# A change to a kernel

A Trainium2 kernel in raw Bass. Each change is traced through the code before it is run; then its result is given, and at the end why.

## The inputs

From the reference program:

~~~python
kernel_name = 'mk_seq_preln_d1_jaxref_r8_92be91'
_drawn_inputs = setup_inputs
def setup_inputs(seed: int=0):
    np.random.seed(seed)
    _w = jnp.asarray
    def _L0_attn_setup():
        import jax, jax.numpy as jnp
        import numpy as np
        B, L, D = (2, 256, 256)
        H, HK = (32, 8)
        HD = D // H
        W = 128
        key = jax.random.key(seed)
        ks = jax.random.split(key, 5)
        s = 1.0 / np.sqrt(D).astype(np.float32)
        return {'x': jax.random.normal(ks[0], (B, L, D), jnp.float32), 'wq': jax.random.normal(ks[1], (D, D), jnp.float32) * s, 'wk': jax.random.normal(ks[2], (D, HK * HD), jnp.float32) * s, 'wv': jax.random.normal(ks[3], (D, HK * HD), jnp.float32) * s, 'wo': jax.random.normal(ks[4], (D, D), jnp.float32) * s}
    _L0_attn_in = _L0_attn_setup()
    def _L0_ffn_setup():
        import jax, jax.numpy as jnp
        import numpy as np
        E, TOPK, H, I, NSH = (8, 2, 256, 640, 2)
        B, S = (2, 128)
        key = jax.random.key(seed)
        ks = jax.random.split(key, 8)
        sc = 0.02
        return {'x': jax.random.normal(ks[0], (B, S, H), dtype=jnp.float32), 'w_router': jax.random.normal(ks[1], (E, H), dtype=jnp.float32), 'wg': jax.random.normal(ks[2], (E, I, H), dtype=jnp.float32) * sc, 'wu': jax.random.normal(ks[3], (E, I, H), dtype=jnp.float32) * sc, 'wd': jax.random.normal(ks[4], (E, H, I), dtype=jnp.float32) * sc, 'sg': jax.random.normal(ks[5], (NSH, I, H), dtype=jnp.float32) * sc, 'su': jax.random.normal(ks[6], (NSH, I, H), dtype=jnp.float32) * sc, 'sd': jax.random.normal(ks[7], (NSH, H, I), dtype=jnp.float32) * sc}
    _L0_ffn_in = _L0_ffn_setup()
    _d = {'L0_attn_x': _L0_attn_in['x'], 'L0_attn_wq': _L0_attn_in['wq'], 'L0_attn_wk': _L0_attn_in['wk'], 'L0_attn_wv': _L0_attn_in['wv'], 'L0_attn_wo': _L0_attn_in['wo'], 'L0_ffn_w_router': _L0_ffn_in['w_router'], 'L0_ffn_wg': _L0_ffn_in['wg'], 'L0_ffn_wu': _L0_ffn_in['wu'], 'L0_ffn_wd': _L0_ffn_in['wd'], 'L0_ffn_sg': _L0_ffn_in['sg'], 'L0_ffn_su': _L0_ffn_in['su'], 'L0_ffn_sd': _L0_ffn_in['sd']}
    _x0 = _d['L0_attn_x']
    _d['L0_attn_x'] = jax.random.normal(jax.random.fold_in(jax.random.key(seed), 1), (2, 1024, 256), dtype=_x0.dtype)
    del _x0
    return _d
def setup_inputs(seed=0):
    import zlib
    import numpy as np
    out = dict(_drawn_inputs(seed))
    spreads = {}
    factors = {'L0_ffn_w_router': 3.41, 'L0_ffn_wg': 2.991, 'L0_ffn_wu': 2.963, 'L0_ffn_wd': 2.961}
    for name, (base, spread) in spreads.items():
        noise = np.random.default_rng([zlib.crc32(name.encode()), seed]).standard_normal(out[name].shape)
        drawn = base * np.exp(spread * noise) if base else spread * noise
        out[name] = jnp.asarray(drawn.astype(out[name].dtype))
    for name, factor in factors.items():
        out[name] = (out[name] * factor).astype(out[name].dtype)
    return out
~~~

## The kernel

This version passes the check below. Parts that the changes do not touch are left out, as marked.

~~~python
from contextlib import ExitStack
import numpy as np
import concourse.bass as bass
from concourse import mybir
P = 128
B, L, D = 2, 1024, 256
T = B * L
NT = T // P
H, KV, HD = 32, 8, 8
REP = H // KV
BAND = 128
E, TOPK, I, NSH = 8, 2, 640, 2
KD = D // P
KI = I // P
# ... lines 15 to 17 left out
NG = B * KV
# ... lines 19 to 21 left out
SCALE = 1.0 / float(np.sqrt(np.float32(HD)))
# ... lines 23 to 25 left out
ROWS = PARTS * PARTS * HD
SHIFT_ROWS = 2
PARTNERS = (3, 2, 2)
PAIR_ROWS = HD * sum(PARTNERS)
HALF = P // 2
assert PAIR_ROWS + SHIFT_ROWS <= HALF
NTILE = TOPK * T // P + E
NSLOT = NTILE * P
BLOCKS, BW = KD + 1, 2 * I
assert KI * D == BW
WSLOTS = 4
# ... lines 37 to 44 left out
I32 = mybir.dt.int32
U32 = mybir.dt.uint32
ds = bass.ds
QC, KT = L // 512, L // P
FIRST = 1
QP, QW = L // (2 * P), 2 * P
RING = 12
BUFS = 3
# ... lines 53 to 117 stand in the diff
    return [c for c, x in TURN.items() if step == x + after]
EXP_STEP, RANK_STEP, TABLE_STEPS = 23, 27, (35, 37)
def build(nc, x, wq, wk, wv, wo, wr, wexp, wsh, out):
    q_scr = nc.dram_tensor("q_scr", [PARTS, NG, HD, REP * L], BF16).ap()
    k_scr = nc.dram_tensor("k_scr", [PARTS, NG * HD, L], BF16).ap()
    shift_scr = nc.dram_tensor("shift_scr", [NG, SHIFT_ROWS, REP * KT, P], BF16).ap()
    w_scr = nc.dram_tensor("w_scr", [E * BLOCKS, P, 2, BW], F32).ap()
    o_scr = nc.dram_tensor("o_scr", [QC, NG, REP, 2 * HD, CT], F32).ap()
    xn_scr = nc.dram_tensor("xn_scr", [T + P, D], F32).ap()
    ctx = ExitStack()
    with ctx:
        def sb(name, shape, dt=F32):
            return ctx.enter_context(nc.sbuf_tensor(name, shape, dt))[tuple(slice(None) for _ in shape)]
        def sem(name):
            return ctx.enter_context(nc.semaphore(name))
# ... lines 133 to 155 left out
        tile_need = sb("tile_need", [P, NTILE], I32)
        tile_after = sb("tile_after", [P, NTILE], I32)
        tile_first = sb("tile_first", [P, NTILE])
        adds_before = sb("adds_before", [P, NTILE])
        last_pairs = sb("last_pairs", [P, 1], I32)
        tile_end = sb("tile_end", [P, E], I32)
        steps = sb("steps", [P, NTILE])
        tile_starts = sb("tile_starts", [P, NTILE + 1])
        prio = sb("prio", [P, NT, E])
        selb = sb("selb", [P, NT, E], BF16)
# ... lines 166 to 173 stand in the diff
        fence = sb("fence", [P, 2 * WSLOT + ARENA])
        start = nc.sbuf_base - 4 * (2 * WSLOT + ARENA)
        def at(name, shape, dt, word):
            return nc.alloc_sbuf_tensor_at(name, shape, dt, offset=start + 4 * word)[tuple(slice(None) for _ in shape)]
        wr_all = at("wr_all", [P, WSLOTS, BLOCKS, 2, BW], F32R, 0)
        arena = at("arena", [P, ARENA], F32, 2 * WSLOT)
        X2, HSH = 2 * WSLOT, 2 * WSLOT + 2 * KD * T
        HR = 3
        x2T = at("x2T", [P, 2, KD, T], F32R, 2 * WSLOT + X2)
        hsh = at("hsh", [P, HR, 2, CT], F32R, 2 * WSLOT + HSH)
        w_staged = wr_all[:, 1, 1:3]
# ... lines 185 to 191 left out
        prob = carve(RING * REP * QW).rearrange("p (c h q) -> p c h q", c=RING, h=REP)
# ... lines 193 to 227 left out
        raw = at("raw", [P, 2, BW], F32, 2 * WSLOT + top[0])
# ... lines 229 to 233 left out
        qst = carve(2 * REP // 2 * L // 2).bitcast(BF16).rearrange("p (s h q) -> p s h q", s=2, h=REP // 2)
        kst = carve(2 * L // 2).bitcast(BF16).rearrange("p (s k) -> p s k", s=2)
# ... lines 236 to 257 left out
        ps = ctx.enter_context(nc.psum_tensor("ps", [P, 8, 512], F32))[:, :, :]
        w_in, const = sem("w_in"), sem("const")
        dve_step, pool_step = sem("dve_step"), sem("pool_step")
        a_xn, a_tp, a_xT, a_proj, a_v, a_vsb = (sem(n) for n in ("a_xn", "a_tp", "a_xT", "a_proj", "a_v", "a_vsb"))
        a_p0, a_rem, a_p1, a_p2 = (sem(n) for n in ("a_p0", "a_rem", "a_p1", "a_p2"))
        qk_stored = [sem("qk_stored0"), sem("qk_stored1")]
        shift_stored = sem("shift_stored")
        m_in, m_scores, m_free, m_t, m_shift = (sem(n) for n in ("m_in", "m_scores", "m_free", "m_t", "m_shift"))
# ... lines 266 to 271 stand in the diff
        c_xT, c_xTc, c_lg, c_lsb = (sem(n) for n in ("c_xT", "c_xTc", "c_lg", "c_lsb"))
        r_exp, r_sel, r_rank, r_hot, r_table, r_tiles, r_index = (sem(n) for n in (
            "r_exp", "r_sel", "r_rank", "r_hot", "r_table", "r_tiles", "r_index"))
        w_raw, w_stored = [sem("w_raw0"), sem("w_raw1")], [sem("w_stored0"), sem("w_stored1")]
        w_hi, w_split, w_ready = sem("w_hi"), sem("w_split"), sem("w_ready")
        w_loaded = [sem(f"w_loaded{n}") for n in range(WSLOTS)]
        c_xlo, s_hi, s_split, e_xlo, e_hThi, r_pos, r_pos_hot, r_place = (sem(n) for n in (
            "c_xlo", "s_hi", "s_split", "e_xlo", "e_hThi", "r_pos", "r_pos_hot", "r_place"))
        s_gu, s_act, s_hid, s_down, s_out = (sem(n) for n in ("s_gu", "s_act", "s_hid", "s_down", "s_out"))
        e_in = [sem("e_in0"), sem("e_in1")]
        e_tx, e_xT, e_gu, e_act, e_hid, e_th, e_hT, e_mm, e_y = (sem(n) for n in (
            "e_tx", "e_xT", "e_gu", "e_act", "e_hid", "e_th", "e_hT", "e_mm", "e_y"))
        row_out = [sem(f"row_out{c}") for c in range(NC)]
        e_added = [sem("e_added0"), sem("e_added1")]
        y_free, now_ix = sem("y_free"), sem("now_ix")
        shift_low, shift_high = sem("shift_low"), sem("shift_high")
        apart = sem("apart")
        ln_var, ln_sd = sem("ln_var"), sem("ln_sd")
        first_const, zero_ready, ident_ready, vaug_ready = sem("first_const"), sem("zero_ready"), sem("ident_ready"), sem("vaug_ready")
        x_in = [sem(f"x_in{c}") for c in range(NC)]
        a_sq, a_norm, u_norm, u_top, u_root, u_row, u_bias, u_flag = (sem(n) for n in (
            "a_sq", "a_norm", "u_norm", "u_top", "u_root", "u_row", "u_bias", "u_flag"))
        u_shift, u_step, a_normax = sem("u_shift"), sem("u_step"), sem("a_normax")
        band_ready = sem("band_ready")
# ... lines 296 to 304 left out
        def wait_apart(eng, what, value):
            eng.wait_ge(what, value)
            eng.sem_inc(apart, 1)
        def layernorm(eng, src, dst, base, n0, xn_done, round_):
# ... lines 309 to 322 left out
            for t in range(TPC):
                last = nc.vector.tensor_scalar(dst(t), src(t), meanvar[:, t, 0:1], rstd[:, t:t + 1],
# ... lines 325 to 340 left out
        def store_parts(eng, c):
            b, qc = divmod(c, QC)
            for m in range(3):
                eng.wait_ge(a_p2, c * 3 + m + 1)
                r0, r = (b * (H * HD) + m * P, P) if m < 2 else (b * (KV * HD), KV * HD)
# ... lines 346 to 348 left out
        def _(sp):
# ... lines 350 to 371 left out
            def load_stack(n, s):
                for half in range(2):
                    x0, r0 = half * (REP // 2 * L), half * HALF + SHIFT_ROWS
# ... lines 375 to 391 left out
            def load_shift(n, s):
                for half in range(2):
                    r0, n0 = half * HALF, half * (REP // 2 * KT)
# ... lines 395 to 398 left out
            with sp.If(sp.value_load(flag[0:1, 0:1], min_val=0, max_val=1) > 0):
                for qc in range(QC):
                    sp.wait_ge(qk_stored[qc], B * QK_STORE + FIRST)
                with sp.Fori(0, NG) as n:
                    sp.wait_ge(m_scores, n * (REP * KT) + FIRST)
# ... lines 404 to 407 left out
                sp.wait_ge(shift_stored, 32 + 16 * NG + FIRST)
                sp.wait_ge(m_scores, NG * REP * KT + FIRST)
# ... lines 410 to 420 left out
                             shift_fill).then_inc(shift_stored, 16)
                sp.wait_ge(shift_stored, 48 + FIRST)
            def load_pair(n, s):
                load_stack(n, s)
                load_shift(n, s)
            def store_acc(n, qc):
                sp.wait_ge(acc_free, n * QC + (2 + qc + 1))
# ... lines 428 to 461 stand in the diff
            with sp.Fori(0, LOOPED) as it:
                for s in range(2):
                    group_io(it * 2 + s, s, True, True, True)
            for n in range(2 * LOOPED, NG - 1):
                group_io(n, n % 2, n < SPLIT_PAIRS, n + 1 < NG - 1, n + 2 < NG)
            def load_sums(c):
                b, qc = divmod(c, QC)
                for k in range(KD):
                    for part, dst in ((0, numer), (1, denom)):
# ... lines 471 to 473 left out
            sp.wait_ge(o_stored[0], 16 * REP * KV + FIRST)
            load_sums(0)
            group_io(NG - 1, 1, False, False, False)
            for c in range(1, NC):
                b, qc = divmod(c, QC)
                sp.wait_ge(o_stored[qc], 16 * REP * KV * (b + 1) + FIRST)
                sp.wait_ge(c_proj, c * 2 + FIRST)
                load_sums(c)
            sp.wait_ge(p_free, (NG + 1) * UNITS)
            for qc in range(QC):
                sp.wait_ge(o_stored[qc], 16 * REP * NG + FIRST)
            for p in range(2):
                sp.wait_ge(w_stored[p], 16 * SPLIT_PAIRS + FIRST)
# ... lines 487 to 510 left out
            for e in range(WSLOTS, E):
                tiles = sp.value_load(tile_end[0:1, e - WSLOTS:e - WSLOTS + 1], min_val=0, max_val=NTILE)
# ... lines 513 to 518 left out
        def _(pool):
            n = [0]
            def step(ins):
                n[0] += 1
                ins.then_inc(pool_step, 1)
                pool.wait_ge(pool_step, n[0])
# ... lines 525 to 558 left out
            nc.gpsimd.iota(prio[:, :, :], [[0, NT], [-1, E]], base=E, channel_multiplier=0,
                           allow_small_or_imprecise_dtypes=True).then_inc(const, 1)
            pool.wait_ge(a_xn, 2)
            step(nc.gpsimd.memset(vaug[:, :, :, :], 0.0))
            nc.gpsimd.memset(vaug[:, :, :, HD:2 * HD], 1.0).then_inc(vaug_ready, 1)
            wide = (2 * KT - 1) * P
            step(nc.gpsimd.memset(bandmask[:, :], MASKED))
            step(nc.gpsimd.affine_select(out=bandmask[:, :], in_=bandmask[:, :], compare_op=ALU.is_gt, fill=0.0,
                                         base=(KT - 1) * P, pattern=[[-1, wide]], channel_multiplier=1))
# ... lines 568 to 599 stand in the diff
            with pool.Fori(0, NG) as n_:
                for a in range(QP):
                    mask_pair(n_, a)
            def stage(dst, src, n):
                nc.gpsimd.tensor_copy(dst, src).then_inc(now_ix, 1)
                wait_apart(pool, now_ix, n)
            def gather(j, p, n):
                need = pool.value_load(tile_need[0:1, ds(j, 1)], min_val=1, max_val=E)
# ... lines 608 to 612 left out
            def add(j, i, p, n):
                pool.wait_ge(e_y, j + 1 + FIRST)
                stage(now_to[:, p:p + 1], slot_to[:, ds(j, 1)], n)
                after = pool.value_load(tile_after[0:1, ds(j, 1)], min_val=16, max_val=16 * (NTILE // 2 + 1))
                wait_apart(pool, e_added[1 - p], after)
# ... lines 618 to 644 left out
        def _(act):
# ... lines 646 to 653 left out
            def first_parts(c):
                qc = c % QC
                act.wait_ge(qk_stored[qc], c // QC * QK_STORE + FIRST)
                for m in range(3):
                    r = P if m < 2 else KV * HD
                    act.wait_ge(a_proj, c * 3 + m + 1)
                    nc.scalar.copy(parts[0:r, qc, m, 0, :], ps[0:r, 2 + m, :]).then_inc(a_p0, 1)
                    act.wait_ge(a_p0, c * 3 + m + 1)
                    nc.scalar.activation(squares[0:r, qc, m, :], parts[0:r, qc, m, 0, :], ACT.Square).then_inc(a_sq, 1)
                    act.wait_ge(a_rem, c * 3 + m + 1)
                    nc.scalar.copy(parts[0:r, qc, m, 1, :], rem[0:r, qc, m, :]).then_inc(a_p1, 1)
# ... lines 665 to 677 left out
            store_parts(act, NC - 1)
            act.wait_ge(u_top, 1)
            nc.scalar.activation(norm_row[0:1, 3:4], norm_row[0:1, 2:3], ACT.Sqrt).then_inc(u_root, 1)
            act.wait_ge(const, N_CONST)
            nc.scalar.activation(exp_of_one[0:1, :], ones_row[0:1, 0:1], ACT.Exp)
            act.wait_ge(u_shift, 1)
# ... lines 684 to 713 stand in the diff
                    nc.scalar.copy(x2T[:, 0, k, ds(c * CT, CT)], ps[:, 6 + k, :]).then_inc(c_xT, 1)
                act.dma_start(xn_scr[ds(c * CT, CT), :].rearrange("(t p) d -> p t d", p=P), xnc).then_inc(c_kept, 16)
            def shared(c):
                for q in range(STEPS):
                    step = c * STEPS + q
                    act.wait_ge(s_gu, step + 1)
# ... lines 720 to 727 left out
                    if step == EXP_STEP:
                        act.wait_ge(c_lsb, NC + FIRST)
                        nc.scalar.activation(rt[:, 0, :, :], logits[:, :, :], ACT.Exp, scale=-1.0).then_inc(r_exp, 1)
# ... lines 731 to 760 left out
        def _(dve):
# ... lines 762 to 771 left out
            def last_parts(c):
                b, qc = divmod(c, QC)
# ... lines 774 to 814 left out
            for s in range(2):
                nc.vector.tensor_copy(qst[0:1, s, :, :].rearrange("p h q -> p (h q)"),
                                      ps[0:1, 7, 128:129].to_broadcast([1, REP // 2 * L])).then_inc(shift_low, 1)
            dve.wait_ge(shift_high, 2)
            nc.vector.tensor_copy(shift_fill, ps[:, 7, 128:129].to_broadcast([P, 512])).then_inc(u_bias, 1)
            base = NC * A_DVE
            dve.wait_ge(u_flag, 2)
            with dve.If(dve.value_load(flag[0:1, 0:1], min_val=0, max_val=1) > 0):
                dve.wait_ge(band_ready, 1)
                with dve.Fori(0, NG) as g:
                    for q in range(REP * KT):
                        wait_apart(dve, m_scores, g * (REP * KT) + (q + 1) + FIRST)
# ... lines 827 to 833 left out
                    nc.vector.tensor_scalar(shift[0:REP * KT, 0, :], ps[0:REP * KT, 7, 0:P], -1.0, None, ALU.mult) \
                        .then_inc(m_step, 1)
                    dve.wait_ge(m_step, g + 1)
                    nc.vector.scalar_tensor_tensor(out=shift[0:REP * KT, 1, :], in0=ps[0:REP * KT, 7, 0:P], scalar=-1.0,
                                                   in1=shift[0:REP * KT, 0, :], op0=ALU.mult, op1=ALU.subtract) \
                        .then_inc(m_shift, 1)
            def stage_values(g, s):
# ... lines 841 to 869 stand in the diff
                wait_apart(dve, w_stored[p], n * 16 + FIRST if stored is None else stored)
                nc.vector.tensor_copy(hi, raw[:, p, :]).then_inc(w_hi, 1)
                dve.wait_ge(w_hi, n * 2 + (p + 1))
                nc.vector.tensor_tensor(lo, raw[:, p, :], hi.bitcast(F32), ALU.subtract).then_inc(w_split, 1)
            SPLIT_PAIRS = E * BLOCKS // 2
            def shared_place(n, p):
                j, block = divmod(n * 2 + p - E * BLOCKS, BLOCKS)
                return wr_all[:, j, block, 0, :], wr_all[:, j, block, 1, :]
            def split_part(n, p):
                if isinstance(n, int) and n >= SPLIT_PAIRS:
# ... lines 880 to 908 stand in the diff
            INVERT = 4
            def invert(c, i):
                if i == 0:
                    dve.wait_ge(c_in, c * 64 + 64)
                n = CT // INVERT
                nc.vector.reciprocal(denom[:, :, i * n:(i + 1) * n], denom[:, :, i * n:(i + 1) * n]).then_inc(dve_step, 1)
# ... lines 915 to 929 left out
            def xT_copy(c):
                dve.wait_ge(c_tp, c + 1)
                dve.wait_ge(c_xT, c * KD + KD)
                nc.vector.tensor_tensor(x2T[:, 1, :, ds(c * CT, CT)], ps[:, 6:8, :],
                                        x2T[:, 0, :, ds(c * CT, CT)].bitcast(F32), ALU.subtract).then_inc(c_xlo, 1)
# ... lines 935 to 990 left out
            score, eq, first, second, s2, sel, pre = (rt[:, i] for i in range(1, 8))
# ... lines 992 to 1181 left out
        def _(pe):
            def transpose_x(c):
                pe.wait_ge(a_xn, c + 1)
                for k in range(KD):
                    for t in range(TPC):
                        last = nc.tensor.transpose(ps[:, k, t * P:(t + 1) * P], xn1[:, c % 2, t, k * P:(k + 1) * P],
# ... lines 1188 to 1197 left out
            for c in range(NC):
                pe.wait_ge(a_xT, c * KD + KD)
                for m in range(3):
# ... lines 1201 to 1203 left out
                    for k in range(KD):
                        last = nc.tensor.matmul(ps[0:r, 2 + m, :], w[:, k, :], x1T[:, c % 2, k, :],
# ... lines 1206 to 1210 left out
                for t in range(TPC):
                    for k in range(KD):
                        last = nc.tensor.matmul(ps[:, 5, t * 64:(t + 1) * 64], x1T[:, c % 2, k, t * P:(t + 1) * P],
# ... lines 1214 to 1217 left out
                for m in range(3):
                    last = nc.tensor.matmul(ps[32 * m:32 * m + 32, 6, :], headsum[:, m // 2, :],
                                            squares[:, c % QC, m, :], start=True, stop=True)
                last.then_inc(a_norm, 1)
# ... lines 1222 to 1228 left out
            with pe.If(pe.value_load(flag[0:1, 0:1], min_val=0, max_val=1) > 0):
                pe.wait_ge(u_bias, 1)
                with pe.Fori(0, NG) as n:
                    pe.wait_ge(m_in, n * STACK_IN + STACK_IN)
                    for h in range(REP):
                        for qt in range(KT):
                            q = h * KT + qt
                            pe.wait_ge(m_free, n * (REP * KT) + (q + 1))
                            for half in range(2):
                                last = nc.tensor.matmul(ps[:, 2 * (q % 2) + half, :], gqst[0:ROWS, h, qt * P:(qt + 1) * P],
                                                        gkst[0:ROWS, half * 512:(half + 1) * 512], start=True, stop=True)
                            last.then_inc(m_scores, 1)
                    pe.wait_ge(m_free, n * (REP * KT) + (REP * KT + 2))
# ... lines 1242 to 1309 stand in the diff
                pe.wait_ge(c_lsb, c + FIRST)
                for t in range(TPC):
                    if c == 0 and t == TPC // 2:
                        pe.wait_ge(acc_free, 2 + NG * QC)
                    for k in range(KD):
                        last = nc.tensor.matmul(ps[:, 6 + t // 2, t % 2 * D:(t % 2 + 1) * D],
                                                numer[:, k, t * P:(t + 1) * P], wo_sb[:, k, :],
                                                start=(k == 0), stop=(k == KD - 1))
                    if t % 2:
                        last.then_inc(c_proj, 1)
            def transpose_rows(c):
                pe.wait_ge(c_xn, c + 1)
                for k in range(KD):
                    for t in range(TPC):
                        last = nc.tensor.transpose(ps[:, 6 + k, t * P:(t + 1) * P], xnc[:, t, k * P:(k + 1) * P],
                                                   ident[:, :])
                last.then_inc(c_tp, 1)
            def router(c):
                pe.wait_ge(c_xTc, c + 1)
                for t in range(TPC):
                    for k in range(KD):
                        last = nc.tensor.matmul(ps[:, 6, t * E:(t + 1) * E], xTc[:, k, t * P:(t + 1) * P],
                                                wr_sb[:, k, :], start=(k == 0), stop=(k == KD - 1))
                last.then_inc(c_lg, 1)
# ... lines 1334 to 1338 left out
            def slot_products(k):
# ... lines 1340 to 1343 left out
                for t in range(NT):
                    last = nc.tensor.matmul(ps[:, 6, 0:2 * NTILE], pos_hot[k][:, t, :],
# ... lines 1346 to 1348 left out
            def shared_up(c, q):
                pe.wait_ge(s_hid, c * STEPS + max(q - 1, 0) + FIRST)
                for half in range(2):
                    o = half * I + (q % KI) * P
                    for w, v in UP_PRODUCTS:
                        if q == 0 and half == 0 and v:
                            pe.wait_ge(c_xlo, c + 1)
                        for k in range(KD):
                            last = nc.tensor.matmul(ps[:, 2 * (q % 2) + half, :], wr_all[:, q // KI, k, w, o:o + P],
# ... lines 1358 to 1360 left out
            def shared_down(c, q):
# ... lines 1362 to 1365 left out
                for t in range(TPC):
                    for w, v in PRODUCTS:
                        last = nc.tensor.matmul(ps[:, 4 + t // 2, t % 2 * D:(t % 2 + 1) * D],
# ... lines 1369 to 1376 left out
            def routed_xT(j, p, half):
                pe.wait_ge(e_in[p], half * 16 + 16)
                pe.wait_ge(e_xlo, j + FIRST)
                for k in range(KD):
                    last = nc.tensor.transpose(ps[:, 7, k * P:(k + 1) * P], xsb[:, p, k * P:(k + 1) * P], ident[:, :])
# ... lines 1382 to 1390 left out
            def routed_up(p, slot, pieces):
                for n0, n in pieces:
                    for k in range(KD):
                        for w, v in PRODUCTS:
                            last = nc.tensor.matmul(ps[:, n0 // 512, 0:n], xsT[:, p, v, k, :],
# ... lines 1396 to 1472 left out
def kernel(**inputs):
# ... lines 1474 to 1493 left out
    args = [nc.dram_tensor(k, v.shape, mybir.dt.from_np(v.dtype), kind="ExternalInput").ap() for k, v in arrays.items()]
    args.append(nc.dram_tensor("out", (T + P, D), F32, kind="ExternalOutput").ap())
# ... lines 1496 to 1498 left out
~~~

## The check

Each version is built for the chip and then run in the instruction-level simulator with its race detector on. The run must end, and the outputs must be finite and agree with the reference within bounds. A version can fail by a data race, a semaphore race, a deadlock, NaN or inf, wrong values, a read of memory that it has not written, or a refusal by the build. The simulator fills memory that was never written with NaN and refuses most reads of bytes that still belong to an earlier tile. The race detector takes semaphore waits and drains, with what follows from them, as order. Queue order serves between TensorE's matmuls and transposes, except in the row-tile case below; on another engine it does not order a compute instruction's write after an earlier compute instruction's read, whatever the distance. It also counts as data races, when nothing orders them, two engines on one PSUM bank and 32-partition quadrant, reads included; two matmuls from different row tiles of one tiling mode into one bank and quadrant; and two Pool instructions in which different Q7 cores both read or both write the same 16 partitions, the cores being counted from each operand's start partition. A wait on an engine's compute instruction covers its earlier compute instructions. Most reads of SBUF or PSUM bytes last written under another tensor's name are refused, padding included.

## Change 1, to the kernel above

~~~diff
--- before.py
+++ after.py
@@ -53,65 +53,100 @@
 LAG = 3
 def slot_of(e):
     return (e + 2) % WSLOTS
-def tiles_of(a):
-    masked = [2 * a, 2 * a - 1 if a else 2, 2 * a + 1]
-    return masked + [kt for kt in range(KT) if kt not in masked]
-UNIT = [(a, kt) for a in range(QP) for kt in tiles_of(a)]
+PLAIN, MIXED, MERGED = "plain", "mixed", "merged"
+BELOW, SOURCE, OWN = range(3)
+def plain_of(a):
+    return [kt for kt in range(KT) if kt not in (2 * a - 1, 2 * a, 2 * a + 1)]
+def unit(a, kt):
+    return a * KT + kt
+UNIT = [(a, kt) for a in range(QP) for kt in range(KT)]
 UNITS = len(UNIT)
+def below_of(a):
+    return unit(a, 2 * a - 1)
 def source_of(a):
-    return a * KT
-def below_of(a):
-    return a * KT + 1
+    return unit(a, 2 * a)
 def own_of(a):
-    return a * KT + 2
-SOURCES = [source_of(a) for a in range(1, QP)]
-EXP_NO = {k: i for i, k in enumerate(k for k in range(UNITS) if k not in SOURCES)}
-NEXP = len(EXP_NO)
-BY_BANK = [own_of(0)] + [below_of(a) for a in range(1, QP)]
-MERGED = {own_of(0): 2}
-for _a in range(1, QP):
-    MERGED[below_of(_a)], MERGED[own_of(_a)] = 3 * _a + 1, 3 * _a + 2
-NMERGE = max(MERGED.values())
+    return unit(a, 2 * a + 1)
+MIXED_AT, MERGED_AT = (8, 13, 17, 22), (7, 12, 18, 23)
+X_BANK = (7, 7, 7, 6)
+def exponentials():
+    plain = iter([(PLAIN, a, kt) for a in range(QP) for kt in plain_of(a)])
+    special = {j: (kind, a, None) for kind, where in ((MIXED, MIXED_AT), (MERGED, MERGED_AT)) for a, j in enumerate(where)}
+    return [special[j] if j in special else next(plain) for j in range(len(special) + sum(len(plain_of(a)) for a in range(QP)))]
+EXPS = exponentials()
+NEXP = len(EXPS)
+TURNS = (((3, 4), ((3, 4, 1), (3, 5, 1), (0, 3))),
+         ((5, 7, (0, 0)), ((0, 2),)),
+         ((6, (0, 1), 8), ((0, 4), (0, 5), (0, 6))),
+         ((9, (1, 0), 10, 12), ((0, 7),)),
+         ((11, (1, 1)), ((1, 0), (1, 4), (1, 5))),
+         ((13, (2, 0), 14, 15), ((1, 6), (0, 0), (0, 1))),
+         ((16, 18), ((1, 2),)),
+         ((17, (2, 1), 19), ((1, 7), (1, 1), (1, 3), (2, 0))),
+         ((20, 21, (3, 0), 23), ((2, 1),)),
+         ((22, (3, 1)), ((2, 2), (2, 4))),
+         ((24, 25), ((2, 7), (2, 5), (2, 6))),
+         ((26, 27), ((2, 3), (3, 0), (3, 1))),
+         ((28, NEXP, NEXP + 1), ((3, 2), (3, 3), (3, 7), (3, 6))),
+         ((NEXP + 2,), ()))
+AHEAD = 3
+def issue_order():
+    order = [e for products, _ in TURNS for e in products if isinstance(e, int)]
+    order = [e - NEXP for e in order if e >= NEXP] + [e for e in order if e < NEXP]
+    assert sorted(order) == list(range(NEXP)) and order[0:AHEAD] == list(range(AHEAD))
+    return order
+ISSUE = issue_order()
+ISSUE_NO = {e: i for i, e in enumerate(ISSUE)}
 def buffers():
-    buf, turn = [], [0, 1, 2]
-    for k in range(UNITS):
-        if k % KT == 3 and k // KT in (1, 3):
-            i, j = (k - 3) % BUFS, (k - 2) % BUFS
-            turn[i], turn[j] = turn[j], turn[i]
-        buf.append(turn[k % BUFS])
+    buf = {}
+    for i, e in enumerate(ISSUE):
+        buf[e] = i if i < BUFS else buf[i - BUFS]
+    assert [buf[NEXP - BUFS + i] for i in range(BUFS)] == list(range(BUFS))
     return buf
 BUF = buffers()
-SLOT = [k % RING for k in range(UNITS)]
-def tenant_before(k, place):
+def slot_of_unit(k):
+    a, kt = UNIT[k]
+    if kt in plain_of(a):
+        return 6 + plain_of(a).index(kt)
+    return 3 * (a % 2) + (kt - 2 * a + 1)
+SLOT = [slot_of_unit(k) for k in range(UNITS)]
+def exps_of(k):
+    a, kt = UNIT[k]
+    if kt in plain_of(a):
+        return EXPS.index((PLAIN, a, kt))
+    return max(MERGED_AT[a], MIXED_AT[a])
+def slots_written(e):
+    kind, a, kt = EXPS[e]
+    if kind == PLAIN:
+        return [unit(a, kt)]
+    if a == 0:
+        return [source_of(0), own_of(0)] if kind == MERGED else [own_of(0)]
+    return [below_of(a), own_of(a)]
+def tenant_before(k):
     for v in range(k - 1, -1, -1):
-        if place[v] == place[k]:
+        if SLOT[v] == SLOT[k]:
             return 0, v
     for v in range(UNITS - 1, -1, -1):
-        if place[v] == place[k]:
+        if SLOT[v] == SLOT[k]:
             return 1, v
 def value_order():
-    order, at = [], [[] for _ in range(UNITS)]
-    for a in range(QP):
-        x = a * KT
-        for j, units in ((x + 3, (x + 1, x + 3)), (x + 6, (x,)), (x + 7, (x + 2, x + 4)), (x + 9, (x + 5, x + 6)), (x + 11, (x + 7,))):
-            order += units
-            back, j = divmod(j, UNITS)
-            for u in units:
-                if j == 3 and back:
-                    at[j].insert(0, (back, u))
-                else:
-                    at[j].append((back, u))
-    for j in range(UNITS):
-        at[j].sort(key=lambda v: (-v[0], order.index(v[1])))
-    return {k: i for i, k in enumerate(order)}, at
-VALUE_NO, VALUES_AT = value_order()
+    order = [v for back in range(2) for _, values in TURNS for v in values if len(v) == 2 + back]
+    order = [unit(*v[0:2]) for v in order]
+    assert sorted(order) == list(range(UNITS))
+    return {k: i for i, k in enumerate(order)}
+VALUE_NO = value_order()
+FIRST_VALUE = [min(VALUE_NO[k] for k in range(UNITS) if UNIT[k][0] // 2 == qc) for qc in range(QC)]
+LAST_VALUE = [max(VALUE_NO[k] for k in range(UNITS) if UNIT[k][0] // 2 == qc) for qc in range(QC)]
 MASK_OPS = 3 + 4 * (QP - 1)
+NMERGE = 2 * QP
 def masks_before(k):
     a, kt = UNIT[k]
     m = 3 + 4 * (a - 1)
+    if kt in plain_of(a):
+        return None
     if a == 0:
-        return {0: 2, 1: 3}.get(kt)
-    return {below_of(a): m + 2, source_of(a): m + 3, own_of(a): m + 4}.get(k)
+        return {source_of(0): 2, own_of(0): 3}[k]
+    return {below_of(a): m + 2, source_of(a): m + 3, own_of(a): m + 4}[k]
 STEPS = NSH * KI
 TURN = {1: -1, 2: 6, 3: 13}
 def turned(step, after):
@@ -166,8 +201,7 @@
         before = sb("before", [P, P], BF16)
         onesb = sb("onesb", [P, P], BF16)
         exp_of_one = sb("exp_of_one", [P, 1])
-        keep_own = sb("keep_own", [P, P])
-        keep_below = sb("keep_below", [P, P])
+        keep = sb("keep", [P, 2, P])
         WEXP = BLOCKS * BW
         WSLOT = 2 * WEXP
         ARENA = 29952
@@ -266,6 +300,7 @@
         m_step = sem("m_step")
         st_in = [sem("st_in0"), sem("st_in1")]
         s_ready, s_free, masked, p_free, acc_free = (sem(n) for n in ("s_ready", "s_free", "masked", "p_free", "acc_free"))
+        x_ready = sem("x_ready")
         v_staged, merged, keep_ready = sem("v_staged"), sem("merged"), sem("keep_ready")
         o_stored = [sem("o_stored0"), sem("o_stored1")]
         c_in, c_oT, c_proj, c_xn, c_kept, c_tp = (sem(n) for n in ("c_in", "c_oT", "c_proj", "c_xn", "c_kept", "c_tp"))
@@ -428,34 +463,34 @@
                 for h in range(REP):
                     sp.dma_start(o_scr[qc, ds(n, 1), h, :, :].rearrange("o r t -> (o r) t"),
                                  osb[32 * h:32 * h + 2 * HD, qc, :]).then_inc(o_stored[qc], 16)
-            def load_raw(n, blocks, first):
+            def load_raw(n, p, blocks, first):
+                sp.wait_ge(w_split, n * 2 + (p + 1))
+                sp.dma_start(raw[:, p, :], blocks[ds(n * 2 + (p - first), 1)].rearrange("o p n -> (o p) n")) \
+                    .then_inc(w_raw[p], 16)
+            def store_split(n, p):
+                sp.wait_ge(w_split, n * 2 + (p + 3))
+                sp.dma_start(w_scr[ds(n * 2 + p, 1)].rearrange("o p w n -> (o p) (w n)"),
+                             w_staged[:, p].rearrange("p w n -> p (w n)").bitcast(F32)).then_inc(w_stored[p], 16)
+            SPLIT_PAIRS = E * BLOCKS // 2
+            def load_next(n, p):
+                if isinstance(n, int) and n >= SPLIT_PAIRS:
+                    load_raw(n, p, wsh, E * BLOCKS)
+                else:
+                    load_raw(n, p, wexp, 0)
+            def group_io(n, s, split, following, more):
+                store_acc(n, 0)
                 for p in range(2):
-                    sp.wait_ge(w_split, n * 2 + (p + 1))
-                    sp.dma_start(raw[:, p, :], blocks[ds(n * 2 + (p - first), 1)].rearrange("o p n -> (o p) n")) \
-                        .then_inc(w_raw[p], 16)
-            def store_split(n):
-                for p in range(2):
-                    sp.wait_ge(w_split, n * 2 + (p + 3))
-                    sp.dma_start(w_scr[ds(n * 2 + p, 1)].rearrange("o p w n -> (o p) (w n)"),
-                                 w_staged[:, p].rearrange("p w n -> p (w n)").bitcast(F32)).then_inc(w_stored[p], 16)
-            SPLIT_PAIRS = E * BLOCKS // 2
-            def load_next(n):
-                if isinstance(n, int) and n >= SPLIT_PAIRS:
-                    load_raw(n, wsh, E * BLOCKS)
-                else:
-                    load_raw(n, wexp, 0)
-            def group_io(n, s, split, following, more):
-                if split:
-                    store_split(n)
-                if following:
-                    load_next(n + 1)
-                store_acc(n, 0)
+                    if split:
+                        store_split(n, p)
+                    if following:
+                        load_next(n + 1, p)
                 if more:
-                    sp.wait_ge(s_ready, n * UNITS + UNITS)
+                    sp.wait_ge(s_ready, n * NEXP + NEXP)
                     load_pair(n + 2, s)
                 store_acc(n, 1)
             sp.wait_ge(band_ready, 1)
-            load_next(0)
+            for p in range(2):
+                load_next(0, p)
             for qc in range(QC):
                 sp.wait_ge(qk_stored[qc], B * QK_STORE + FIRST)
             LOOPED = SPLIT_PAIRS // 2 - 1
@@ -568,32 +603,30 @@
             nc.gpsimd.affine_select(out=bandmask[:, :], in_=bandmask[:, :], compare_op=ALU.is_ge, fill=0.0,
                                     base=BAND - (KT - 1) * P, pattern=[[1, wide]], channel_multiplier=-1) \
                 .then_inc(band_ready, 1)
-            for keep, own in ((keep_own, True), (keep_below, False)):
-                step(nc.gpsimd.memset(keep[:, :], 1.0))
-                nc.gpsimd.affine_select(out=keep[:, :], in_=keep[:, :], compare_op=ALU.is_ge if own else ALU.is_gt, fill=0.0,
+            for side, own in enumerate((True, False)):
+                step(nc.gpsimd.memset(keep[:, side, :], 1.0))
+                nc.gpsimd.affine_select(out=keep[:, side, :], in_=keep[:, side, :], compare_op=ALU.is_ge if own else ALU.is_gt, fill=0.0,
                                         base=0, pattern=[[-1 if own else 1, P]], channel_multiplier=1 if own else -1) \
                     .then_inc(keep_ready, 1)
             def keep_part(dst, src, own):
                 nc.gpsimd.affine_select(
                     out=dst, in_=src, compare_op=ALU.is_ge if own else ALU.is_gt, fill=0.0, base=0,
                     pattern=[[0, REP], [-1 if own else 1, P]], channel_multiplier=1 if own else -1).then_inc(masked, 1)
-            def exp_done(n, k):
-                wait_apart(pool, s_free, n * NEXP + (BUFS + EXP_NO[k] + 1))
+            def exp_done(n, e):
+                wait_apart(pool, s_free, n * NEXP + (BUFS + e + 1))
             def mask_pair(n, a):
                 left, right = slice(0, P), slice(P, QW)
                 both, own = prob[:, SLOT[source_of(a)]], prob[:, SLOT[own_of(a)]]
+                exp_done(n, MERGED_AT[a])
                 if a == 0:
-                    exp_done(n, source_of(a))
                     keep_part(both[:, :, left], both[:, :, left], True)
                 else:
                     below = prob[:, SLOT[below_of(a)]]
-                    back, v = tenant_before(source_of(a), SLOT)
-                    pool.wait_ge(p_free, n * UNITS + (UNITS * (1 - back) + VALUE_NO[v] + 1))
-                    exp_done(n, below_of(a))
+                    back, v = tenant_before(source_of(a))
+                    wait_apart(pool, p_free, n * UNITS + (UNITS * (1 - back) + VALUE_NO[v] + 1))
                     keep_part(both[:, :, left], below[:, :, left], True)
                     wait_apart(pool, masked, n * MASK_OPS + (3 + 4 * (a - 1) + 1))
                     keep_part(below[:, :, left], below[:, :, left], False)
-                exp_done(n, own_of(a))
                 keep_part(both[:, :, right], own[:, :, right], False)
                 wait_apart(pool, masked, n * MASK_OPS + (3 + 4 * (a - 1) + 3 if a else 2))
                 keep_part(own[:, :, right], own[:, :, right], True)
@@ -684,30 +717,37 @@
             for s in range(2):
                 nc.scalar.copy(qst[HALF:HALF + 1, s, :, :].rearrange("p h q -> p (h q)"),
                                ps[HALF:HALF + 1, 7, 128:129].to_broadcast([1, REP // 2 * L])).then_inc(shift_high, 1)
+            def probs_of(k0, side0, k1, side1):
+                first = (SLOT[k0] * REP * 2 + side0) * P
+                apart_by = (SLOT[k1] * REP * 2 + side1) * P - first
+                flat = prob.rearrange("p c h q -> p (c h q)")[:, first:first + 2 * apart_by]
+                return flat.rearrange("p (s x) -> p s x", s=2)[:, :, 0:REP * QW] \
+                    .rearrange("p s (h y) -> p h s y", y=QW)[:, :, :, 0:P]
             act.sem_inc(p_free, UNITS)
             for n in range(NG):
-                for k in EXP_NO:
-                    back, v = tenant_before(k, SLOT)
-                    act.wait_ge(p_free, n * UNITS + (UNITS * (1 - back) + VALUE_NO[v] + 1))
-                    act.wait_ge(s_ready, n * UNITS + (k + 1))
-                    score = ps[:, 2 * BUF[k]:2 * BUF[k] + 2, :]
-                    if k in BY_BANK:
-                        for bank in range(2):
-                            act.wait_ge(merged, n * NMERGE + (MERGED[k] - 1 + bank))
-                            last = nc.scalar.activation(
-                                prob[:, SLOT[k], 2 * bank:2 * bank + 2, :].rearrange("p h q -> p (h q)"), score[:, bank, :],
-                                ACT.Exp, scale=SCALE)
-                        last.then_inc(s_free, 1)
-                        continue
-                    if k in MERGED:
-                        act.wait_ge(merged, n * NMERGE + MERGED[k])
-                    if k == source_of(0):
-                        nc.scalar.activation(prob[:, SLOT[k], :, 0:P],
-                                             score.rearrange("p b (h q) -> p (b h) q", q=QW)[:, :, 0:P], ACT.Exp,
+                for e, (kind, a, kt) in enumerate(EXPS):
+                    for k in slots_written(e):
+                        back, v = tenant_before(k)
+                        act.wait_ge(p_free, n * UNITS + (UNITS * (1 - back) + VALUE_NO[v] + 1))
+                    if kind == MERGED:
+                        act.wait_ge(merged, n * NMERGE + (2 * a + 2))
+                    else:
+                        act.wait_ge(s_ready, n * NEXP + (ISSUE_NO[e] + 1))
+                    score = ps[:, 2 * BUF[e]:2 * BUF[e] + 2, :]
+                    if kind == PLAIN:
+                        nc.scalar.activation(prob[:, SLOT[unit(a, kt)], :, :].rearrange("p h q -> p (h q)"),
+                                             score.rearrange("p b x -> p (b x)"), ACT.Exp, scale=SCALE).then_inc(s_free, 1)
+                    elif kind == MIXED and a == 0:
+                        nc.scalar.activation(prob[:, SLOT[own_of(0)], :, 0:P],
+                                             score.rearrange("p b (h q) -> p (b h) q", q=QW)[:, :, P:QW], ACT.Exp,
                                              scale=SCALE).then_inc(s_free, 1)
                     else:
-                        nc.scalar.activation(prob[:, SLOT[k], :, :].rearrange("p h q -> p (h q)"),
-                                             score.rearrange("p b x -> p (b x)"), ACT.Exp, scale=SCALE).then_inc(s_free, 1)
+                        if kind == MERGED:
+                            halves = probs_of(below_of(a) if a else source_of(0), 0, own_of(a), 1)
+                        else:
+                            halves = probs_of(below_of(a), 1, own_of(a), 0)
+                        nc.scalar.activation(halves, score.rearrange("p b (h s q) -> p (b h) s q", h=2, s=2), ACT.Exp,
+                                             scale=SCALE).then_inc(s_free, 1)
             def x2_out(c):
                 act.wait_ge(c_tp, c + 1)
                 for k in range(KD):
@@ -841,29 +881,17 @@
                 nc.vector.tensor_copy(vst[:, s, :, :], vaug[:, ds(g, 1), :, :].rearrange("p o t c -> p (o t) c")) \
                     .then_inc(v_staged, 1)
             def acc_out(g, qc):
-                dve.wait_ge(p_free, g * UNITS + (UNITS + (qc + 1) * (UNITS // QC)))
+                dve.wait_ge(p_free, g * UNITS + (UNITS + LAST_VALUE[qc] + 1))
                 dve.wait_ge(o_stored[qc], g * (16 * REP) + FIRST)
                 nc.vector.tensor_copy(osb[:, qc, :], ps[:, 6 + qc, :]).then_inc(acc_free, 1)
-            def half_of(k, right, banks):
-                part = slice(P, QW) if right else slice(0, P)
-                return ps[:, 2 * BUF[k] + banks.start:2 * BUF[k] + banks.stop, :] \
-                    .rearrange("p b (h q) -> p (b h) q", q=QW)[:, :, part]
-            def merge(into, source, right, keep, banks):
-                heads = 2 * (banks.stop - banks.start)
-                nc.vector.copy_predicated(half_of(into, right, banks),
-                                          keep[:, :].bitcast(I32).unsqueeze(1).to_broadcast([P, heads, P]),
-                                          half_of(source, right, banks)).then_inc(merged, 1)
-            def merge_first(g):
-                wait_apart(dve, s_free, g * NEXP + (BUFS + EXP_NO[source_of(0)] + 1))
-                wait_apart(dve, s_ready, g * UNITS + (own_of(0) + 1))
+            def merge_pair(g, a):
+                sides = slice(0 if a else 1, 2)
                 for bank in range(2):
-                    merge(own_of(0), source_of(0), True, keep_below, slice(bank, bank + 1))
-            def merge_pair(g, a):
-                wait_apart(dve, s_ready, g * UNITS + (below_of(a) + 1))
-                for bank in range(2):
-                    merge(below_of(a), source_of(a), False, keep_own, slice(bank, bank + 1))
-                wait_apart(dve, s_ready, g * UNITS + (own_of(a) + 1))
-                merge(own_of(a), source_of(a), True, keep_below, slice(0, 2))
+                    wait_apart(dve, x_ready, g * NMERGE + (2 * a + bank + 1))
+                    into = ps[:, 2 * BUF[MERGED_AT[a]] + bank, :].rearrange("p (h s q) -> p h s q", h=2, s=2)[:, :, sides, :]
+                    source = ps[:, X_BANK[a], :].rearrange("p (h s q) -> p h s q", h=2, s=2)[:, :, sides, :]
+                    mask = keep[:, sides, :].bitcast(I32).unsqueeze(1).to_broadcast([P, 2, sides.stop - sides.start, P])
+                    nc.vector.copy_predicated(into, mask, source).then_inc(merged, 1)
             def split(n, p, into, stored):
                 hi, lo = into(p)
                 dve.wait_ge(w_raw[p], n * 16 + 16)
@@ -880,29 +908,27 @@
                     split(n, p, lambda p: shared_place(n, p), 16 * SPLIT_PAIRS + FIRST)
                 else:
                     split(n, p, lambda p: (w_staged[:, p, 0, :], w_staged[:, p, 1, :]), None)
-            def group(g, s, following, more):
+            def group(g, s, more):
                 merge_pair(g, 1)
-                split_part(g, 1)
                 merge_pair(g, 2)
                 acc_out(g, 0)
                 merge_pair(g, 3)
-                if following:
-                    split_part(g + 1, 0)
-                merge_first(g + 1)
+                split_part(g, 0)
+                split_part(g, 1)
                 acc_out(g, 1)
+                merge_pair(g + 1, 0)
                 if more:
                     stage_values(g + 2, s)
             stage_values(0, 0)
             stage_values(1, 1)
             dve.wait_ge(keep_ready, 2)
-            merge_first(0)
-            split_part(0, 0)
+            merge_pair(0, 0)
             LOOPED = SPLIT_PAIRS // 2 - 1
             with dve.Fori(0, LOOPED) as it:
                 for s in range(2):
-                    group(it * 2 + s, s, True, True)
+                    group(it * 2 + s, s, True)
             for n in range(2 * LOOPED, NG - 1):
-                group(n, n % 2, n + 1 < NG - 1, n + 2 < NG)
+                group(n, n % 2, n + 2 < NG)
             def x_rows(c, t):
                 return xres[:, ds(c * TPC + t, 1), :].rearrange("p o d -> p (o d)")
             first_base = base
@@ -1242,68 +1268,85 @@
                     pe.wait_ge(m_shift, n + FIRST)
                     nc.tensor.transpose(ps[0:REP * KT, 7, 0:P], rowmax[:, :], ident[:, :]).then_inc(m_t, 1)
                 pe.wait_ge(m_shift, NG + FIRST)
-            def scores(n, s, turn, k):
-                if k == 0:
+            def score(s, bank, half, place, qt, tiles, kt):
+                r0 = half * HALF
+                return nc.tensor.matmul(
+                    ps[:, bank, :].rearrange("p (h q) -> p h q", h=2)[:, :, place * P:(place + tiles) * P],
+                    kst[r0:r0 + HALF, s, kt * P:(kt + 1) * P], qst[r0:r0 + HALF, s, :, qt * P:(qt + tiles) * P],
+                    start=True, stop=True)
+            def scores(n, s, turn, i):
+                if i == 0:
                     pe.wait_ge(st_in[s], turn * PAIR_IN + PAIR_IN)
-                back, v = tenant_before(k, BUF)
-                if v in EXP_NO:
-                    pe.wait_ge(s_free, n * NEXP + (BUFS - back * NEXP + EXP_NO[v] + 1))
-                if v in (source_of(a) for a in range(QP)):
-                    a = UNIT[v][0]
-                    pe.wait_ge(merged, n * NMERGE + MERGED[own_of(a)])
-                a, kt = UNIT[k]
-                for half in range(2):
-                    r0 = half * HALF
-                    last = nc.tensor.matmul(ps[:, 2 * BUF[k] + half, :], kst[r0:r0 + HALF, s, kt * P:(kt + 1) * P],
-                                            qst[r0:r0 + HALF, s, :, a * QW:(a + 1) * QW], start=True, stop=True)
+                pe.wait_ge(s_free, n * NEXP + (i + 1))
+                e = ISSUE[i]
+                kind, a, kt = EXPS[e]
+                left, right = 2 * a, 2 * a + 1
+                pieces = {PLAIN: [(0, left, 2, kt)],
+                          MERGED: [(0, left, 1, left - 1 if a else left), (1, right, 1, right)],
+                          MIXED: [(0, right, 1, left - 1)] * (a > 0) + [(1, left, 1, right)]}[kind]
+                for piece in pieces:
+                    for half in range(2):
+                        last = score(s, 2 * BUF[e] + half, half, *piece)
                 last.then_inc(s_ready, 1)
+            def source(n, s, a, half):
+                if half:
+                    pe.wait_ge(merged, n * NMERGE + (2 * a + 1))
+                elif a == 0:
+                    pe.wait_ge(acc_free, n * QC + 2)
+                elif X_BANK[a] == X_BANK[a - 1]:
+                    pe.wait_ge(merged, n * NMERGE + 2 * a)
+                else:
+                    pe.wait_ge(acc_free, n * QC + 3)
+                piece = (0, 2 * a, 2, 2 * a) if a else (1, 1, 1, 0)
+                score(s, X_BANK[a], half, *piece).then_inc(x_ready, 1)
             def values(n, s, k):
                 a, kt = UNIT[k]
                 qc, no = a // 2, VALUE_NO[k]
-                if k in EXP_NO:
-                    pe.wait_ge(s_free, n * NEXP + (BUFS + EXP_NO[k] + 1))
+                pe.wait_ge(s_free, n * NEXP + (BUFS + exps_of(k) + 1))
                 if masks_before(k):
                     pe.wait_ge(masked, n * MASK_OPS + masks_before(k))
                 if no == 0:
                     pe.wait_ge(v_staged, n + 1)
-                if no % (UNITS // QC) == 0:
+                if no == FIRST_VALUE[qc]:
                     pe.wait_ge(acc_free, n * QC + (qc + 1))
+                    if qc:
+                        pe.wait_ge(merged, n * NMERGE + 6)
                 for h in range(REP):
                     last = nc.tensor.matmul(ps[32 * h:32 * h + 32, 6 + qc, a % 2 * QW:(a % 2 + 1) * QW], vst[:, s, kt, :],
-                                            prob[:, SLOT[k], h, :], start=(no % KT == 0), stop=(no % KT == KT - 1))
+                                            prob[:, SLOT[k], h, :], start=(no == FIRST_VALUE[qc]),
+                                            stop=(no == LAST_VALUE[qc]), skip_group_check=True)
                 last.then_inc(p_free, 1)
-            def turn_of(n, s, turn, j, before, after):
-                ahead = j + LAG
-                if ahead < UNITS:
-                    scores(n, s, turn, ahead)
-                elif after:
-                    scores(n + 1, 1 - s, turn + s, ahead - UNITS)
-                for back, k in VALUES_AT[j]:
-                    if not back:
-                        values(n, s, k)
+            def turn_of(n, s, turn, t, before, after):
+                products, ended = TURNS[t]
+                for p in products:
+                    if not isinstance(p, int):
+                        source(n, s, *p)
+                    elif p < NEXP:
+                        scores(n, s, turn, ISSUE_NO[p])
+                    elif after:
+                        scores(n + 1, 1 - s, turn + s, ISSUE_NO[p - NEXP])
+                for v in ended:
+                    if len(v) == 2:
+                        values(n, s, unit(*v))
                     elif before:
-                        values(n - 1, 1 - s, k)
-            SPILL = 1 + max(j for j in range(UNITS) if any(back for back, _ in VALUES_AT[j]))
+                        values(n - 1, 1 - s, unit(*v[0:2]))
             def group(n, s, turn):
-                for j in range(SPILL, UNITS):
-                    turn_of(n, s, turn, j, True, True)
-                for j in range(SPILL):
-                    turn_of(n + 1, 1 - s, turn + s, j, True, True)
-            for k in range(LAG):
-                scores(0, 0, 0, k)
-            for j in range(SPILL):
-                turn_of(0, 0, 0, j, False, True)
+                for t in range(1, len(TURNS)):
+                    turn_of(n, s, turn, t, True, True)
+                turn_of(n + 1, 1 - s, turn + s, 0, True, True)
+            for i in range(AHEAD):
+                scores(0, 0, 0, i)
+            turn_of(0, 0, 0, 0, False, True)
             pe.wait_ge(u_bias, 1)
             with pe.Fori(0, NG // 2 - 1) as it:
                 group(it * 2, 0, it)
                 group(it * 2 + 1, 1, it)
             group(NG - 2, 0, NG // 2 - 1)
-            for j in range(SPILL, UNITS):
-                turn_of(NG - 1, 1, NG // 2 - 1, j, True, False)
-            for j in range(SPILL):
-                for back, k in VALUES_AT[j]:
-                    if back:
-                        values(NG - 1, 1, k)
+            for t in range(1, len(TURNS)):
+                turn_of(NG - 1, 1, NG // 2 - 1, t, True, False)
+            for v in TURNS[0][1]:
+                if len(v) == 3:
+                    values(NG - 1, 1, unit(*v[0:2]))
             pe.wait_ge(acc_free, 2 + NG * QC - 1)
             def project(c):
                 pe.wait_ge(c_oT, c + 1)
~~~

### Trace

1. Hunks in order.
 - Tables: EXPS, TURNS, ISSUE, BUF, SLOT and VALUE_NO replace the per-unit order. X_BANK names bank 7 or 6.
 - `keep` replaces two masks; its shape is [P, 2, P]. Semaphore `x_ready` is new.
 - SP: `load_raw` and `store_split` run per p, and the `s_ready` wait uses NEXP.
 - Pool: masks wait on `exp_done(n, MERGED_AT[a])`.
 - ACT: one loop over EXPS, with `probs_of` views into `prob`.
 - DVE: `merge_pair` waits on `x_ready` only, and the splits move after merge 3.
 - PE: `score`, `scores`, `source`, `values` and `turn_of` follow TURNS.

2. Counts. QP = 4 and KT = 8. Plain exponentials number 6+5+5+5 = 21, plus 8 special gives NEXP = 29. Plain a=0 takes e0..5, a=1 takes 6, 9, 10, 11, 14, a=2 takes 15, 16, 19, 20, 21, and a=3 takes 24..28. UNITS = 32 and NMERGE = 8.

3. Issue order from TURNS: 0,1,2,3,4,5,7,6,8,9,10,12,11,13,14,15,16,18,17,19,20,21,23,22,24..28. That is 29 distinct numbers, so the assert holds. BUF by `buf[i - BUFS]`: e5=2, e7=0, e6=1, e8=2, e9=1, e10=0, e12=2, e11=1, e13=0, e14=1, e15=2, e16=0, e18=1, e17=2, e19=0, e20=2, e21=1, e23=0, e22=2, e24=1, e25=2, e26=0, e27=1, e28=2. The second assert needs buf[26..28] = 0, 1, 2, and it holds.

4. Are score buffers reused safely by PE against ACT? Issue i waits `s_free, n * NEXP + (i + 1)`. With the base of BUFS, that means exponentials up to i-3 are done, and the buffer is exactly that of exponential i-3. At i=11 (e12) the wait covers exponential 8, the last user of buffer 2. In the next group i=0 waits for exponential 26, buffer 0. This closes.

5. Are the `probs_of` views in bounds? For a=0 merged: slot 1 side 0 gives first = 1024, and slot 2 side 1 gives 2176, so apart_by = 1152 and the slice ends at 3328 of 12288. For a=1 mixed: first = 3200, second = 5120, end 7040. Each keeps 1024 elements, viewed as 4 heads by 256 with 128 taken. Three free dims match the score view (4, 2, 128). This closes.

6. Can the source matmuls collide in bank 7 across row tiles? Half 1 starts at partition 64. `source(.., half=1)` waits `merged` at 2a+1, so DVE has consumed half 0. Half 0 for a=1 and a=2 waits 2a, covering the prior pair. For a=3, bank 6 waits `acc_free, n * QC + 3`, which is acc_out(n, 0). The first value into bank 7, (2,0), waits `merged` 6, meaning sources 0 to 2 are consumed. The sources are ordered.

7. Does the value accumulation survive one `start` per bank? The first value of qc=0 is (0,3). The Trainium skill's PSUM page says the first matmul's flag clears the bits of the whole bank and quadrant, and later matmuls overwrite where clear and add where set. The other column half therefore begins clean. This closes.

8. What orders a merge after the score it merges into? Only `wait_apart(dve, x_ready, g * NMERGE + (2 * a + bank + 1))`. The target is `ps[:, 2 * BUF[MERGED_AT[a]] + bank, :]`. The wait covers the score only if PE issued it before that source.
 - a=0: the turn is `(5, 7, (0, 0))`. Score 7 precedes the source, and this closes.
 - a=1: MERGED_AT is 12, and the turn is `(9, (1, 0), 10, 12)`. Source (1,0) brings `x_ready` to 3 before scores 10 and 12 are issued.

9. Following a=1, group 0. BUF[12] = 2, so the targets are banks 4 and 5. After `merge_pair(0, 0)` and its two increments, DVE enters `merge_pair(0, 1)` and waits for `x_ready` 3. It then runs `copy_predicated` into bank 4, partitions 0..127. PE goes on to score 10, then waits `s_free` 12 and writes banks 4 and 5 as score 12. Does score 12 wait on `merged`? `scores` waits only on `st_in` and `s_free`. Does DVE wait on `s_ready`? That wait was removed with the old `merge_pair`. The first later PE wait on this merge is `source(1, 1)` at `merged` 3, after score 12. Neither direction is ordered.

10. A second party is present: exponential 8 also has buffer 2, so ACT reads bank 4 for it. DVE waits on no `s_free` value, and the source behind `x_ready` 3 is issued before PE's `s_free` 12 wait at score 12, so DVE's bank 4 write is also unordered against that ACT read. The PSUM page says two engines on one bank and quadrant at once collide, even at different addresses.

11. Does bank 1 of the same pair suffer? It waits `x_ready` 4, from source (1,1) in the following turn `(11, (1, 1))`, after score 12. Bank 5 is covered. For a=2, `(13, (2, 0), 14, 15)` precedes `(16, 18)`, and for a=3, `(20, 21, (3, 0), 23)` puts the source before 23. The bank 0 hole recurs for both.

12. Does a deadlock come earlier? `source(1, 1)` needs `merged` 3, which needs only `x_ready` 3, already given. acc_out(n, 0) needs the last qc=0 value, (1,3), in turn 7, before source (3,0) in turn 8. DVE reaches it after merge 2. SP's stores of half p wait for `w_split` from split_part(g, p), whose raw data was loaded earlier. Nothing circular shows.

13. Are the new operands legal and written? `keep` is written by Pool on both sides, and DVE waits `keep_ready` 2. `copy_predicated` takes its mask from SBUF and one data source from PSUM, with three free dims. No refusal is visible.

14. Weighing: the unordered write to bank 4 at a=1 exists on every schedule, in the first group, against PE's score 12 and ACT's exponential 8. Wrong values could follow from a merge overwritten by its score, but the race detector would meet the unordered pair first. The forecast is a data race on PSUM.

Verdict before the run: it fails with a data race (chance of passing: 4 in 100).

### Result

The version failed with a data race.

~~~text
PsumBankConflict: PSUM bank conflict (core 0): DVE WRITE(ps) and the earlier Activation READ(ps) both use PSUM bank 4, partitions 0-31, and nothing orders them: the earlier instruction is Activation instruction #70 and engine DVE is only synchronized with Activation instructions through #68.
Prior Instruction I-1574 : ACT Activation wait:S[s_ready]>=9 out=[dt.float32@arena_50_set+2048:[[29952, 128], [256, 4], [1, 128]]] in=[dt.float32@ps_set+2176:[[4096, 128], [256, 4], [1, 128]], 0, 0.3535533966440824, 0] func=ActivationFunctionType.Exp  update:S[s_free]++1
Current Instruction I-3788 : DVE CopyPredicated out=[dt.float32@ps_set+2048:[[4096, 128], [1, 512]]] in=[dt.int32@keep_set:[[256, 128], [0, 2], [1, 256]], dt.float32@ps_set+3584:[[4096, 128], [1, 512]]]  update:S[merged]++1
~~~

## Trying a fix

Steps 8 to 11 found this: activation I-1574, waiting s_ready 9, is exponential 8, and CopyPredicated I-3788 is merge 1 into bank 4. DVE needs a wait on score MERGED_AT[a]; placed in merge_pair, one line mends every pair and leaves TURNS intact.

~~~diff
--- before.py
+++ after.py
@@ -887,4 +887,5 @@
             def merge_pair(g, a):
                 sides = slice(0 if a else 1, 2)
+                wait_apart(dve, s_ready, g * NEXP + (ISSUE_NO[MERGED_AT[a]] + 1))
                 for bank in range(2):
                     wait_apart(dve, x_ready, g * NMERGE + (2 * a + bank + 1))
~~~

For pair 1 the wait is 12 plus 29 per group. Score 12 itself waits for exponential 8, so both PE's write and ACT's read come before the merge. The new risk is a deadlock, but scores 7, 12, 18 and 23 need exponentials only through 3, 8, 14 and 19, none of which needs its own pair's merge. Left-out lines or a hidden second race remain the main doubt. Chance of passing: 85 in 100.

The patched version passed the check.

The pass confirms that DVE's wait on the score orders every merge after it in the simulator; the patched version was not run on a chip. It cures the fault. The phrase "mends every pair" is too wide: in `(5, 7, (0, 0))` score 7 already precedes the source, so pair 0 needed no mending. Bank 0's merge could never safely precede the score's writes to that bank. The wait also covers the score's last matmul, which writes only the pair's other bank, so an overlap with that one matmul is given up.

## Why change 1 failed

A wait on one product of PE covers only what PE issued before it, and what those instructions had waited for. Before the change, `wait_apart(dve, s_ready, g * UNITS + (below_of(a) + 1))` covered the merge's target directly. The Trainium skill's PSUM page says that two engines colliding on one bank and quadrant raise an error and that a colliding read mostly returns wrong data. On a chip (not run) that needs the two accesses to overlap in time; a merge that runs before its score is lost even without an overlap, because the score overwrites it.

The trace in hindsight. The forecast before the first run was right: step 10 names the reported pair, and steps 8 and 9 give its cause. The result settles that the a=1 merge and exponential 8 are unordered. The merge against score 12 (step 9), and the same hole for a=2 and a=3 (step 11), were not run to a message of their own. The patched version's wait covers every a. Its pass also bears out steps 4, 6 and 12 in the simulator.

To carry over. When a change leaves a consumer waiting on only one of a producer's two semaphores, check in the producer's issue order that the signalled instruction comes after the producer's writes to the banks that the consumer touches after that wait, or that another wait covers them. Check too that the waits carry the completion of the previous reader of any bank that the consumer writes.
